# A change to a kernel

A Trainium2 kernel in raw Bass. Each change is traced through the code before it is run; then its result is given, and at the end why.

## The inputs

From the reference program:

~~~python
kernel_name = 'mk_perceiver_d1_seqx_r2_0635d6'
~~~

The reference program's inputs, by name, type and shape:

~~~text
x: float32 [32, 32, 1024]
ctx_512: float32 [32, 257, 256]
L0_xattn_Wq: float32 [1024, 1024]
L0_xattn_Wkv_expand: float32 [2048, 256]
L0_xattn_Wout: float32 [1024, 1024]
L0_attn_nu_log: float32 [128]
L0_attn_theta_log: float32 [128]
L0_attn_B_re: float32 [128, 1024]
L0_attn_B_im: float32 [128, 1024]
L0_attn_C_re: float32 [1024, 128]
L0_attn_C_im: float32 [1024, 128]
L0_attn_D: float32 [1024]
L0_ffn_in_gamma: float32 [1024]
L0_ffn_in_beta: float32 [1024]
L0_ffn_agg_w: float32 [1024, 1024]
L0_ffn_agg_b: float32 [1024]
L0_ffn_pn_gamma: float32 [1024]
L0_ffn_pn_beta: float32 [1024]
L0_ffn_d1_w: float32 [1024, 4096]
L0_ffn_d1_b: float32 [4096]
L0_ffn_d2_w: float32 [4096, 1024]
L0_ffn_d2_b: float32 [1024]
L0_ffn_bc_w: float32 [1024, 1024]
L0_ffn_bc_b: float32 [1024]
L0_ffn_gate_w: float32 [1024, 1024]
L0_ffn_gate_b: float32 [1024]
L0_ffn_out_gamma: float32 [1024]
L0_ffn_out_beta: float32 [1024]
~~~

## The kernel

This version passes the check below. Parts that the changes do not touch are left out, as marked.

~~~python
from contextlib import ExitStack
import concourse.bass as bass
from concourse import mybir
F32 = mybir.dt.float32
I32 = mybir.dt.int32
ALU = mybir.AluOpType
ACT = mybir.ActivationFunctionType
AX = mybir.AxisListType
P = 128
BANK = 512
TWO_PI = 6.283185307179586
MASKED = -1.0e38
LN_EPS = 1e-5
FFN_EPS = 1e-6
class Count:
    def __init__(self, sem):
        self.sem, self.n, self.term = sem, 0, 0
    def one(self, instruction, by=1):
        instruction.then_inc(self.sem, by)
        self.n += by
        return self.term + self.n
    def enter(self, turn, per_turn):
        self.start, self.per_turn, self.term = self.n, per_turn, turn * per_turn
    def leave(self, turns):
        assert self.n - self.start == self.per_turn, (self.n - self.start, self.per_turn)
        self.n, self.term = self.start + turns * self.per_turn, 0
def build(nc, x, xT, ctxT_d, wkT_d, wvT_d, wqT_d, woT_d, bT_d, cT_d, nu_log, theta_log, Dskip,
          in_gamma, in_beta, agg_w, agg_b, pn_gamma, pn_beta, d1_w, d1_b, d2_w, d2_b,
          bc_w, bc_b, gate_w, gate_b, out_gamma, out_beta, out):
    NB, SQ, D = x.shape
    L = 256
    HEADS = 16
    HD = D // HEADS
    KD, KL = D // P, L // P
    BT = P // SQ
    G = NB // BT
    TG = G // 2
    NST = nu_log.shape[0]
    HID = 4 * D
    NJ = 4
    W4 = D // NJ
    H4 = HID // NJ
    STEPS = 4
    assert SQ == 32 and P == NST and L == 2 * P and W4 == 256 and H4 == 2 * BANK and TG * P == BANK
    x_t = x.rearrange("b s d -> (b s) d").rearrange("(g p) d -> g p d", p=P)
    out_t = out.rearrange("b s d -> (b s) d").rearrange("(g p) d -> g p d", p=P)
    with ExitStack() as ctx:
        mem = ctx.enter_context(nc.sbuf_tensor("mem", [P, 53200], F32))
        ps = ctx.enter_context(nc.psum_tensor("ps", [P, 8 * BANK], F32))
        top = [0]
        def take(cols, at=None):
            lo = top[0] if at is None else at
            if at is None:
                top[0] += cols
            assert lo + cols <= 53200, lo + cols
            return mem[:, lo:lo + cols]
        def shaped(ap, **dims):
            return ap.rearrange("p (" + " ".join(dims) + ") -> p " + " ".join(dims), **dims)
        SLOT = 2 * D
        R_WQ = 0
        R_WKV = KD * D
        R_O = R_WKV + KL * 2 * D
        R_WO = R_O + G * D
        R_BC = R_WO + KD * D
        R_T = R_BC + 4 * D
# ... lines 66 to 78 left out
        R_U = R_T + 8 * D
# ... lines 80 to 83 left out
        QUAD, TOK = KD // 2, 2 * P
# ... lines 85 to 101 left out
        R_STATE = top[0]
        state = [shaped(take(2 * BT * 48), c=2, b=BT, t=48) for _ in range(2)]
        stmp = shaped(take(2 * P), c=2, b=BT, t=SQ)
        R_H = top[0]
        hT = shaped(take(2 * P), c=2, b=BT, t=SQ)
        R_SKIP = top[0]
# ... lines 108 to 140 left out
        ones = take(P)
        causal = take(SQ)
        group_mask = take(NJ)
        small = take(176)
        mvz = shaped(take(2 * G), g=G, c=2)
        zscale = take(G)
        zshift = take(G)
        mv8 = shaped(take(2 * G), g=G, c=2)
        veps8 = take(G)
        rs8 = take(G)
        power8 = take(G)
        tT = shaped(take(2 * P), c=2, m=P)
        ring = [take(SLOT, R_T + (1 + i) * SLOT) for i in range(3)]
        resident = [take(SLOT, R_WKV + i * SLOT) for i in range(2)] + [take(SLOT, R_O + i * SLOT) for i in range(4)] \
            + [take(SLOT, R_WO + i * SLOT) for i in range(4)] \
            + [take(SLOT, R_BC), take(SLOT, R_U + 6 * D), take(SLOT, R_BC + SLOT), take(SLOT, R_U + 2 * D)]
        bc_slot = resident[0:2] + resident[6:8]
        RING, RES = len(ring), len(resident)
        assert R_STATE + 2 * 2 * BT * 48 + 2 * P == R_U + 8 * D
        D1P = 2 * KD
        D2P = HID // P // 2
        PIECES = D1P + D2P
        assert (PIECES - RES) % RING == 0
        s6 = shaped(small[:, 0:12], a=2, c=6)
        mv = small[:, 12:14]
        veps = small[:, 14:15]
        rstd = small[:, 15:16]
        power = small[:, 16:17]
        mx = small[:, 17:33]
        rs = small[:, 33:49]
        ri = small[:, 49:65]
        ssm = small[:, 65:85]
        apow = shaped(small[:, 85:100], l=5, c=3)
        gam = small[:, 100:101]
        s6x = shaped(small[:, 160:172], a=2, c=6)
        mvx = small[:, 172:174]
        s6f = small[:, 101:107]
        s24 = shaped(small[:, 107:131], j=NJ, c=6)
        ssmk = small[:, 131:133]
        powers8 = small[:, 133:141]
        half = small[:, 141:142]
        scratch = small[:, 142:143]
        vz = small[:, 144:152]
        t_sum = [small[:, 152 + e:153 + e] for e in range(2)]
        t_nm = [small[:, 154 + e:155 + e] for e in range(2)]
        t_ssd = [small[:, 156 + e:157 + e] for e in range(2)]
        t_rs = [small[:, 158 + e:159 + e] for e in range(2)]
        x2_d = nc.dram_tensor("x2_spill", [G, P, D], F32, kind="Internal").ap()
        gate_d = nc.dram_tensor("gate_spill", [G, P, D], F32, kind="Internal").ap()
        def bank(i, cols=BANK):
            return ps[:, i * BANK:i * BANK + cols]
        TA, TB = bank(0), bank(1)
        def sem(name):
            return ctx.enter_context(nc.semaphore(name))
        const_ready = sem("const_ready")
        warm_ready = sem("warm_ready")
        ssm_in = sem("ssm_in")
        gam_ready = sem("gam_ready")
        ssm_pool = sem("ssm_pool")
        ssm_act = sem("ssm_act")
        ssm_arg = sem("ssm_arg")
        dve_chain = sem("dve_chain")
        pool_chain = sem("pool_chain")
        ctx_in = [sem(f"ctx_in{g}") for g in range(2)]
        wk_in = [sem(f"wk_in{h}") for h in range(4)]
        wv_in = sem("wv_in")
        xs_in = [sem(f"xs_in{g}") for g in range(2)]
        xT_in = [sem(f"xT_in{g}") for g in range(2)]
        wq_in = [sem(f"wq_in{q}") for q in range(4)]
        wo_in = sem("wo_in")
        b_in, c_in = sem("b_in"), sem("c_in")
        c_negated = sem("c_negated")
        state_zero = sem("state_zero")
        mean_diag, mean_full, xc_ready = sem("mean_diag"), sem("mean_full"), sem("xc_ready")
        v8_ready, rs_ready = sem("v8_ready"), sem("rs_ready")
        proj_full, proj_evac = sem("proj_full"), sem("proj_evac")
        wq_sums, x_sums = sem("wq_sums"), sem("x_sums")
        q_full, q_read = sem("q_full"), sem("q_read")
        first_copied = sem("first_copied")
        probs_zero = sem("probs_zero")
        x_loaded = sem("x_loaded")
        dskip_loaded = sem("dskip_loaded")
        a_full, a_free = sem("a_full"), sem("a_free")
        b_full, b_free = sem("b_full"), sem("b_free")
        var_ready = sem("var_ready")
        rstd_ready = sem("rstd_ready")
        o_full, o_evac = sem("o_full"), sem("o_evac")
        s_full, s_read = sem("s_full"), sem("s_read")
        shifted_ready = sem("shifted_ready")
        exp_ready = sem("exp_ready")
        pT_ready = sem("pT_ready")
        y_full, y_read = sem("y_full"), sem("y_read")
        x1n_ready = sem("x1n_ready")
        xd_ready = sem("xd_ready")
        bu_full, bu_evac = sem("bu_full"), sem("bu_evac")
        h_ready = sem("h_ready")
        c_full, c_read = sem("c_full"), sem("c_read")
        par_loaded = sem("par_loaded")
        gbias_loaded, dbias_loaded = sem("gbias_loaded"), sem("dbias_loaded")
        gw_loaded = sem("gw_loaded")
        slot_in = [sem(f"slot_in{i}") for i in range(RING)]
        slot_used = sem("slot_used")
        res_wkv, res_o, res_wo = sem("res_wkv"), sem("res_o"), sem("res_wo")
        res_one = {r: sem(f"res_one{r}") for r in range(9, RES)}
        zv_ready, zr_ready = sem("zv_ready"), sem("zr_ready")
        st_in, st_full = sem("st_in"), sem("st_full")
        tn_ready = sem("tn_ready")
        z_ready = sem("z_ready")
        hsum_ready, hid_ready = sem("hsum_ready"), sem("hid_ready")
        g_full, g_read = sem("g_full"), sem("g_read")
        tanh_ready = sem("tanh_ready")
        x2_stored = sem("x2_stored")
        agg_loaded, agg_full = sem("agg_loaded"), sem("agg_full")
        old_loaded, zx_loaded = sem("old_loaded"), sem("zx_loaded")
        pick_ready, hl_ready, cl_full = sem("pick_ready"), sem("hl_ready"), sem("cl_full")
        bc_in, bc_full = [sem(f"bc_in{i}") for i in range(4)], sem("bc_full")
        gate_stored = sem("gate_stored")
        gate_in, x2_in = ([sem(f"{name}{i}") for i in range(G)] for name in ("gate_in", "x2_in"))
        gamma_ready = sem("gamma_ready")
        bc_ready = sem("bc_ready")
        tail_in = sem("tail_in")
        bb_full, bb_read = sem("bb_full"), sem("bb_read")
        sum_ready, nm_ready, ssd_ready, rs_done, c_ready = (sem(n) for n in ("sum_ready", "nm_ready", "ssd_ready", "rs_done", "c_ready"))
        xb_full = sem("xb_full")
        fin_ready = sem("fin_ready")
        xd_half, bzero = sem("xd_half"), sem("bzero")
        zshift_ready = sem("zshift_ready")
        passed_dve, passed_pe = sem("passed_dve"), sem("passed_pe")
        out_done = sem("out_done")
        block = ctx.enter_context(nc.Block())
        K0, V0, K1, V1, PROJ = 0, KD, 2 * KD, 3 * KD, 4 * KD
        NP = KD // 2
        P1, P6, P7, P5, P2, P4, P3 = range(1, 8)
        U2, U3, C22, U4, C11, C21, C12 = range(1, 8)
        Q_END = 7 * 2 * NP
        def q_bank(p, product):
            return bank((1, 2, 3, 0)[(7 * p + product - P1) % 4], TOK)
        def score_bank(t, e):
            if t < TG:
                return bank(4 + 2 * (t // 2) + e)[:, t % 2 * TOK:(t % 2 + 1) * TOK]
            return bank((4 if t == TG + 1 else 6) + e, TOK)
        RESIDENT_Q = [2, 4, 5, 8, 9, 12, 14, 16, 18, 20, 22, 24, 27, 29]
        STREAMED_Q = [q for q in range(PIECES) if q not in RESIDENT_Q]
        AGG = KD // 2
        OLD = G - 2
        FIRST = [8, 42, 66, 96, 123]
        GAPS = [(2, 0, 1)] + [(2, 2, 1)] * (STEPS - 1)
        HID_A, HID_B = 11, 18
        def gates_after(step, q):
            first = FIRST[step] + sum(GAPS[step])
            return first + (q + 1) * (FIRST[step + 1] - first) // PIECES
        def half_done(step, q):
            u = gates_after(step, q)
            return divmod(u // KD - 1, 2) if u % KD == 0 and u != gates_after(step, q - 1) else None
        def used_to(step, q):
            assert q in STREAMED_Q
            return AGG - 1 + step * len(STREAMED_Q) + STREAMED_Q.index(q) + 1
        def piece_source(q):
            return d1_w[q] if q < D1P else d2_w[q - D1P]
        def as_piece(slot, q):
            return shaped(slot, j=NJ, n=BANK) if q < D1P else shaped(slot, j=2, n=D)
        @block.sync
        def _(sp):
            sp.dma_start(ctxT[0], ctxT_d[0]).then_inc(ctx_in[0], 16)
            sp.dma_start(x_all[:, 0:TG, :], x_t[0:TG].rearrange("g p d -> p g d")).then_inc(xs_in[0], 16)
            sp.dma_start(wvT, wvT_d).then_inc(wv_in, 16)
            sp.dma_start(xcT[0], xT[0]).then_inc(xT_in[0], 16)
            for q in range(2):
                sp.dma_start(wqT[:, q], wqT_d[q]).then_inc(wq_in[q], 16)
            sp.dma_start(x_all[:, TG:G, :], x_t[TG:G].rearrange("g p d -> p g d")).then_inc(xs_in[1], 16)
            for q in range(2, 4):
                sp.dma_start(wqT[:, q], wqT_d[q]).then_inc(wq_in[q], 16)
            sp.dma_start(xcT[1], xT[1]).then_inc(xT_in[1], 16)
            sp.dma_start(ctxT[1], ctxT_d[1]).then_inc(ctx_in[1], 16)
            for name, w in (("in_g", in_gamma), ("in_b", in_beta), ("agg_b", agg_b), ("pn_g", pn_gamma),
                            ("pn_b", pn_beta), ("d2_b", d2_b), ("bc_b", bc_b)):
                for j in range(NJ):
                    sp.dma_start(packed[name][32 * j:32 * j + 32, :],
                                 w[None, j * W4:(j + 1) * W4].broadcast_to([32, W4])).then_inc(par_loaded, 16)
            sp.wait_ge(q_full, Q_END)
            sp.dma_start(woT, woT_d).then_inc(wo_in, 16)
            sp.dma_start(bT, bT_d).then_inc(b_in, 16)
            sp.wait_ge(q_read, Q_END)
            sp.dma_start(dskip, Dskip[None, :].broadcast_to([P, D])).then_inc(dskip_loaded, 16)
            sp.wait_ge(proj_full, PROJ)
            sp.dma_start(cT, cT_d).then_inc(c_in, 16)
            def load_resident(r, signal):
                sp.dma_start(as_piece(resident[r], RESIDENT_Q[r]), piece_source(RESIDENT_Q[r])).then_inc(signal, 16)
            sp.wait_ge(s_full, G)
            sp.dma_start(x_in, x_t[0, :, :]).then_inc(x_loaded, 16)
            sp.dma_start(gate_bias, gate_b[None, :].broadcast_to([P, D])).then_inc(gbias_loaded, 16)
            sp.dma_start(shaped(ring[0], j=2, n=D), agg_w[0]).then_inc(slot_in[0], 16)
            def store_x2(g):
                sp.wait_ge(c_read, 2 * g + 3)
                sp.dma_start(x2_d[g, :, :], x2).then_inc(x2_stored, 16)
            def next_x(g):
                sp.wait_ge(y_read, 2 * g)
                sp.dma_start(x_in, x_t[g, :, :]).then_inc(x_loaded, 16)
            next_x(1)
            sp.wait_ge(o_full, 2 * G)
            for m in (1, 2):
                sp.dma_start(shaped(ring[m], j=2, n=D), agg_w[m]).then_inc(slot_in[m], 16)
            sp.dma_start(gw, gate_w).then_inc(gw_loaded, 16)
            for r in range(2):
                load_resident(r, res_wkv)
            for i in range(1, G // 2):
                next_x(2 * i)
                store_x2(2 * i - 2)
                next_x(2 * i + 1)
                store_x2(2 * i - 1)
                sp.wait_ge(y_full, 4 * i)
                load_resident(1 + i, res_o)
            sp.wait_ge(y_full, 2 * G)
            sp.dma_start(agg_last, agg_w[AGG - 1]).then_inc(agg_loaded, 16)
            load_resident(5, res_o)
            for r in (6, 7, 8):
                load_resident(r, res_wo)
            store_x2(G - 2)
            sp.wait_ge(xd_ready, G)
            for j in range(NJ):
                sp.dma_start(d1_bias[32 * j:32 * j + 32, :],
                             d1_b[None, j * H4:(j + 1) * H4].broadcast_to([32, H4])).then_inc(dbias_loaded, 16)
            sp.wait_ge(bu_full, G)
            load_resident(10, res_one[10])
            def load_bc(n):
                sp.dma_start(shaped(bc_slot[n], j=2, n=D), bc_w[n]).then_inc(bc_in[n], 16)
            m = AGG - 1
            for step in range(STEPS):
                for q in STREAMED_Q:
                    sp.wait_ge(slot_used, m - RING + 1)
                    sp.dma_start(as_piece(ring[m % RING], q), piece_source(q)).then_inc(slot_in[m % RING], 16)
                    m += 1
                    if step == 0 and q == 3:
                        sp.wait_ge(agg_full, 1)
                        load_resident(9, res_one[9])
                    if step == 0 and q == 15:
                        sp.wait_ge(h_ready, G)
                        load_resident(11, res_one[11])
                    if step == 0 and q == 7:
                        sp.wait_ge(c_full, 2 * G)
                        store_x2(G - 1)
                    if step == 0 and q == 21:
                        load_resident(12, res_one[12])
                    if step == 0 and q == 10:
                        sp.wait_ge(x2_stored, 16 * G)
                        sp.wait_ge(zv_ready, 2)
                        load_resident(13, res_one[13])
                    if step == STEPS - 1 and q == 10:
                        load_bc(0)
            for n in range(1, AGG):
                load_bc(n)
            sp.dma_start(t_gamma, out_gamma[None, :].broadcast_to([P, D])).then_inc(tail_in, 16)
            sp.dma_start(t_beta, out_beta[None, :].broadcast_to([P, D])).then_inc(tail_in, 16)
            def bring_back(t):
                if t < G - 1:
                    sp.wait_ge(gate_stored, 16 * (t + 2))
                    sp.dma_start(gate_back[:, t, :], gate_d[t, :, :]).then_inc(gate_in[t], 16)
                sp.dma_start(x_back[:, t, :], x2_d[t, :, :]).then_inc(x2_in[t], 16)
            for t in range(2):
                bring_back(t)
            sp.wait_ge(slot_used, used_to(STEPS - 1, PIECES - 1))
            for t in range(2, 4):
                bring_back(t)
            sp.wait_ge(bc_full, 1)
            for t in range(4, G):
                bring_back(t)
            for t in range(G):
                sp.wait_ge(fin_ready, 2 * t + 2)
                sp.dma_start(out_t[t, :, :], x_back[:, t, :]).then_inc(out_done, 16)
            sp.wait_ge(out_done, 16 * G)
        @block.gpsimd
        def _(pool):
            chain = Count(pool_chain)
            def then(instruction):
                pool.wait_ge(pool_chain, chain.one(instruction))
            def ones_where_zero(ap, base, pattern, fill=1.0):
                return nc.gpsimd.affine_select(out=ap, in_=ap, compare_op=ALU.not_equal, fill=fill, base=base,
                                               pattern=pattern, channel_multiplier=1)
            then(nc.gpsimd.memset(ident, 0.0))
            then(ones_where_zero(ident, 0, [[-1, P]]))
            then(nc.gpsimd.memset(power8, -0.5))
            nc.gpsimd.memset(ones, 1.0).then_inc(const_ready, 1)
            quad = shaped(probsT[:, 0, :], j=BT, k=SQ)
            then(nc.gpsimd.memset(quad, 0.0))
            then(nc.gpsimd.affine_select(out=quad, in_=quad, compare_op=ALU.is_ge, fill=MASKED, base=0,
                                         pattern=[[-SQ, BT], [-1, SQ]], channel_multiplier=1))
            for j in range(BT):
                then(nc.gpsimd.tensor_copy(causal[32 * j:32 * j + 32, :], quad[32 * j:32 * j + 32, j, :]))
            then(nc.gpsimd.memset(power, -0.5))
            then(nc.gpsimd.memset(powers8, -0.5))
            then(nc.gpsimd.memset(half, 0.5))
            nc.gpsimd.memset(group_mask, 0.0).then_inc(const_ready, 1)
            def power_of(dst, src, exponent):
                return nc.gpsimd.tensor_tensor(dst, src, exponent, ALU.pow)
            for g in range(2):
                tiles = slice(g * TG, (g + 1) * TG)
                pool.wait_ge(v8_ready, g + 1)
                power_of(rs8[:, tiles], veps8[:, tiles], power8[:, tiles]).then_inc(rs_ready, 1)
            pool.wait_ge(const_ready, 2)
# ... lines 440 to 449 left out
            def residual(g, xd=xd):
                pool.wait_ge(var_ready, g + 1)
                power_of(rstd, veps, power).then_inc(rstd_ready, 1)
                if xd is not xd_last and g:
                    pool.wait_ge(c_read, 2 * g + 1)
                if g == 0:
                    pool.wait_ge(dskip_loaded, 16)
                pool.wait_ge(x1n_ready, g + 1)
                nc.gpsimd.tensor_tensor(xd, x1n, dskip, ALU.mult).then_inc(xd_half, 1)
                pool.wait_ge(xd_half, g + 1)
                nc.gpsimd.tensor_tensor(xd, xd, x1, ALU.add).then_inc(xd_ready, 1)
# ... lines 461 to 473 left out
            def deviation(n):
                pool.wait_ge(var_ready, n)
                power_of(rstd, veps, power).then_inc(rstd_ready, 1)
# ... lines 477 to 496 left out
        def _(act):
            A = Count(a_free)
            def copy(dst, src):
                return nc.scalar.activation(dst, src, ACT.Copy)
            def bank_a(dst, src=None):
                act.wait_ge(a_full, A.term + A.n + 1)
                A.one(copy(dst, shaped(TA, k=4, n=P) if src is None else src))
            for h in range(4):
                act.dma_start(wkT[:, h], wkT_d[h]).then_inc(wk_in[h], 16)
            act.dma_start(ssm[:, 0:1], nu_log[:, None]).then_inc(ssm_in, 16)
            act.dma_start(ssm[:, 1:2], theta_log[:, None]).then_inc(ssm_in, 16)
            def projected(p, dst):
                act.wait_ge(proj_full, p + 1)
                copy(dst, bank(p % 3)).then_inc(proj_evac, 1)
            def keys(p):
                if p == K1:
                    act.wait_ge(s_full, TG)
                projected(p, kT[:, p % KD, :])
            def values(p):
                if p == V1:
                    act.wait_ge(o_full, 2 * TG)
                t, n = divmod(p % KD, 2)
                projected(p, v[:, t, n * BANK:(n + 1) * BANK])
            def first_product(p):
                act.wait_ge(q_full, 7 * p + P1)
                if p:
                    act.wait_ge(q_read, 7 * (p - 1) + C11)
                copy(q_first, q_bank(p, P1)).then_inc(first_copied, 1)
            def exponentials(t):
                act.wait_ge(shifted_ready, t + 1)
                if t % TG == 0:
                    act.wait_ge(rs_ready, t // TG + 1)
                nc.scalar.activation(soft[(t + 1) % 3], soft[(t + 1) % 3], ACT.Exp, scale=rs8[:, t:t + 1]).then_inc(exp_ready, 1)
            def attended(t):
                for n in range(2):
                    act.wait_ge(o_full, 2 * t + n + 1)
                    copy(oT[:, t, :, 64 * n:64 * n + 64], shaped(bank(4 + n), k=KD, t=64)).then_inc(o_evac, 1)
# ... lines 534 to 577 left out
            def bu(g):
                act.wait_ge(bu_full, g + 1)
                for c in range(2):
                    last = nc.scalar.activation(state[0][:, c, :, 16:16 + SQ],
                                                shaped(bank(6)[:, c * P:(c + 1) * P], b=BT, t=SQ),
                                                ACT.Copy, scale=gam)
                last.then_inc(bu_evac, 1)
# ... lines 585 to 596 left out
            def z_load(t, turned):
                act.wait_ge(b_full, turned)
                act.dma_start(zst, x2_d[t, :, :]).then_inc(zx_loaded, 16)
            def z_norm(t):
                act.wait_ge(zx_loaded, 16 * t + 16)
                act.wait_ge(zshift_ready, 1 if t < OLD else 2)
                nc.scalar.activation(zst, zst, ACT.Identity, scale=zscale[:, t:t + 1], bias=zshift[:, t:t + 1])\
                    .then_inc(z_ready, 1)
            def tanh(t, tile):
                act.wait_ge(g_read, 2 * t + 4)
                nc.scalar.activation(tile, tile, ACT.Tanh, scale=0.5).then_inc(tanh_ready, 1)
            def half_gate(step, q):
                t, n = half_done(step, q)
                if n == 0:
                    if t + 1 < G:
                        z_norm(t + 1)
                    return
                if t + 1 < G:
                    bank_a(zT[:, 0:4, :])
                if t + 2 < G:
                    z_load(t + 2, G + t + 2 + step + (1 if q >= HID_B else 0))
                tanh(t, gate_out)
                act.wait_ge(tanh_ready, t + 1)
                act.dma_start(gate_d[t, :, :], gate_out).then_inc(gate_stored, 16)
            def gelu(step, i):
                act.wait_ge(hsum_ready, 2 * step + i + 1)
                part = hid[:, i * BANK:(i + 1) * BANK]
                nc.scalar.activation(part, part, ACT.Gelu).then_inc(hid_ready, 1)
            def thought():
                bank_a(tT, shaped(TA[:, 0:2 * P], c=2, m=P))
# ... lines 627 to 662 left out
        def _(dve):
            chain = Count(dve_chain)
            B = Count(b_free)
            def then(instruction):
                dve.wait_ge(dve_chain, chain.one(instruction))
            def bank_b(dst, src=None):
                dve.wait_ge(b_full, B.term + B.n + 1)
                B.one(nc.vector.tensor_copy(dst, shaped(TB, k=4, n=P) if src is None else src))
            def settled():
                dve.sem_inc(passed_dve, 1)
            def norm(dst, src, n):
                dve.wait_ge(rstd_ready, n + 1)
                return nc.vector.tensor_scalar(dst, src, mv[:, 0:1], rstd, ALU.subtract, ALU.mult)
            col = [ssm[:, i:i + 1] for i in range(20)]
            ts, tt, stt = nc.vector.tensor_scalar, nc.vector.tensor_tensor, nc.vector.scalar_tensor_tensor
# ... lines 678 to 709 left out
            def tile_stats(t):
                if t % TG == 0:
                    dve.wait_ge(xs_in[t // TG], 16)
                for i in range(2):
                    ins = nc.vector.bn_stats(s6[:, i, :], x_all[:, t, i * BANK:(i + 1) * BANK])
                    chain.one(ins) if i == 0 else then(ins)
                settled()
                then(nc.vector.bn_aggr(mv8[:, t, :], s6))
            def mean_diagonals(g):
                tiles = slice(g * TG, (g + 1) * TG)
                ts(veps8[:, tiles], mv8[:, tiles, 1], LN_EPS, float(HD), ALU.add, ALU.mult).then_inc(v8_ready, 1)
                if g:
                    dve.wait_ge(mean_full, g)
                for t in range(TG):
                    last = ts(diag[:, t, :], ident, mv8[:, g * TG + t, 0:1], None, ALU.mult)
                last.then_inc(mean_diag, 1)
            def centre(g, ks):
                dve.wait_ge(mean_full, g + 1)
                dve.wait_ge(xT_in[g], 16)
                for k in ks:
                    tt(xcT[g][:, k, :], xcT[g][:, k, :], bank((3, 6)[g]), ALU.subtract).then_inc(xc_ready, 1)
            def wq_s12(p):
                w, (s1, s2, s4) = wqT[:, p], wq_sum[p]
                dve.wait_ge(wq_in[p], 16)
                tt(s1, w[:, lo, P:2 * P], w[:, hi, P:2 * P], ALU.add).then_inc(wq_sums, 1)
                dve.wait_ge(wq_sums, 4 * p + 1)
                tt(s2, s1, w[:, lo, 0:P], ALU.subtract).then_inc(wq_sums, 1)
            def wq_s34(p):
                w, (s1, s2, s4) = wqT[:, p], wq_sum[p]
                tt(w[:, lo, P:2 * P], w[:, lo, 0:P], w[:, lo, P:2 * P], ALU.subtract).then_inc(wq_sums, 1)
                dve.wait_ge(wq_sums, 4 * p + 2)
                tt(s4, w[:, hi, 0:P], s2, ALU.subtract).then_inc(wq_sums, 1)
            def x_t1(g):
                dve.wait_ge(xc_ready, KD * (g + 1))
                if g:
                    dve.wait_ge(q_full, 7 * (NP - 1) + P1)
                tt(x_sum[g][0], xcT[g][:, lo, late], xcT[g][:, lo, early], ALU.subtract).then_inc(x_sums, 1)
            def x_t2(g):
                dve.wait_ge(x_sums, 4 * g + 1)
                if g:
                    dve.wait_ge(q_full, 7 * (NP - 1) + P7)
                tt(x_sum[g][1], xcT[g][:, hi, late], x_sum[g][0], ALU.subtract).then_inc(x_sums, 1)
            def x_t3(g):
                tt(xcT[g][:, lo, late], xcT[g][:, hi, late], xcT[g][:, lo, late], ALU.subtract).then_inc(x_sums, 1)
            def x_t4(g):
                dve.wait_ge(x_sums, 4 * g + 2)
                if g:
                    dve.wait_ge(q_full, 7 * (NP - 1) + P2)
                tt(x_sum[g][2], xcT[g][:, hi, early], x_sum[g][1], ALU.subtract).then_inc(x_sums, 1)
            def u2(p):
                dve.wait_ge(first_copied, p + 1)
                dve.wait_ge(q_full, 7 * p + P6)
                if p:
                    dve.wait_ge(q_read, 7 * p)
                tt(q_u2, q_first, q_bank(p, P6), ALU.add).then_inc(q_read, 1)
            def u3(p):
                dve.wait_ge(q_full, 7 * p + P7)
                dve.wait_ge(q_read, 7 * p + U2)
                tt(q_u3, q_u2, q_bank(p, P7), ALU.add).then_inc(q_read, 1)
            def quarter22(p):
                dve.wait_ge(q_full, 7 * p + P5)
                dve.wait_ge(q_read, 7 * p + U3)
                tt(qT[:, NP + p % NP, late], q_u3, q_bank(p, P5), ALU.add).then_inc(q_read, 1)
            def u4(p):
                tt(q_u2, q_u2, q_bank(p, P5), ALU.add).then_inc(q_read, 1)
            def quarter11(p):
                dve.wait_ge(q_full, 7 * p + P2)
                tt(qT[:, p % NP, early], q_first, q_bank(p, P2), ALU.add).then_inc(q_read, 1)
            def quarter21(p):
                dve.wait_ge(q_full, 7 * p + P4)
                tt(qT[:, NP + p % NP, early], q_u3, q_bank(p, P4), ALU.add).then_inc(q_read, 1)
            def quarter12(p):
                dve.wait_ge(q_full, 7 * p + P3)
                dve.wait_ge(q_read, 7 * p + U4)
                tt(qT[:, p % NP, late], q_u2, q_bank(p, P3), ALU.add).then_inc(q_read, 1)
            def shifted(t):
                dve.wait_ge(s_full, t + 2 - t % 2 if t < TG else t + 1)
                sc = soft[(t + 1) % 3]
                if t >= 3:
                    dve.wait_ge(pT_ready, t - 2)
                mask = causal[:, None, :].broadcast_to([P, HEADS // 2, SQ])
                for e in range(2):
                    ins = tt(sc[:, e::2, :], shaped(score_bank(t, e), h=HEADS // 2, k=SQ), mask, ALU.add)
                    chain.one(ins) if e == 0 else ins.then_inc(s_read, 1)
                dve.wait_ge(s_read, t + 1)
                then(nc.vector.reduce_max(mx, sc, axis=AX.X))
                tt(sc, sc, mx[:, :, None].broadcast_to([P, HEADS, SQ]), ALU.subtract)\
                    .then_inc(shifted_ready, 1)
            def weights(t):
                sc = soft[(t + 1) % 3]
                dve.wait_ge(exp_ready, t + 1)
                then(nc.vector.reduce_sum(rs, sc, axis=AX.X))
                then(nc.vector.reciprocal(ri, rs))
                then(tt(sc, sc, ri[:, :, None].broadcast_to([P, HEADS, SQ]), ALU.mult))
            def turned_weights(t):
                sc = soft[(t + 1) % 3]
                if t == 0:
                    dve.wait_ge(probs_zero, 1)
                if t:
                    dve.wait_ge(o_full, 2 * t)
                for j in range(BT):
                    r = slice(32 * j, 32 * j + 32)
                    last = nc.vector.transpose(probsT[r, :, 32 * j:32 * j + SQ], sc[r].rearrange("p h k -> p (h k)"))
                last.then_inc(pT_ready, 1)
# ... lines 814 to 913 left out
            def residual(g, n):
# ... lines 915 to 924 left out
                if n == 0:
                    chain.one(ins)
                    return
                then(ins)
                settled()
# ... lines 930 to 933 left out
            def level(l):
                s, src, dst = 2 ** l, state[l % 2], state[(l + 1) % 2]
                a, b, nb = (apow[:, l, i:i + 1] for i in range(3))
                now, old = slice(16, 16 + SQ), slice(16 - s, 16 - s + SQ)
                to = dst[:, :, :, now] if l < 4 else hT
                then(stt(stmp.rearrange("p c b t -> p (c b) t"),
                         src.rearrange("p c b t -> p (c b) t")[:, :, old], a,
                         src.rearrange("p c b t -> p (c b) t")[:, :, now], ALU.mult, ALU.add))
                chain.one(stt(to[:, 0], src[:, 1, :, old], nb, stmp[:, 0], ALU.mult, ALU.add))
                ins = stt(to[:, 1], src[:, 0, :, old], b, stmp[:, 1], ALU.mult, ALU.add)
                then(ins) if l < 4 else ins.then_inc(h_ready, 1)
            def recurrence(g):
                dve.wait_ge(bu_evac, g + 2)
                for l in range(5):
                    level(l)
            def last_weights():
                nc.vector.memset(last_weight[:, 0, SQ - 1:SQ], 1.0)
                then(nc.vector.memset(last_weight[:, 1, SQ - 1:SQ], 0.0))
                for l in range(5):
                    s = 2 ** l
                    near, far = slice(SQ - s, SQ), slice(SQ - 2 * s, SQ - s)
                    a, b, nb = (apow[:, l, i:i + 1] for i in range(3))
                    re, im = last_weight[:, 0], last_weight[:, 1]
                    then(ts(last_weight[:, :, far], last_weight[:, :, near], a, None, ALU.mult))
                    chain.one(stt(re[:, far], im[:, near], nb, re[:, far], ALU.mult, ALU.add))
                    then(stt(im[:, far], re[:, near], b, im[:, far], ALU.mult, ALU.add))
            def last_state():
                dve.wait_ge(bu_evac, G + 1)
                u = state[0].rearrange("p c b t -> p (c b) t")[:, :, 16:16 + SQ]
                shape = [P, 2, 2 * BT, SQ]
                then(tt(last_product, u[:, None, :, :].broadcast_to(shape),
                        last_weight[:, :, None, :].broadcast_to(shape), ALU.mult))
                then(nc.vector.reduce_sum(last_sum.rearrange("p w c b -> p (w c b)"),
                                          last_product.rearrange("p w m t -> p (w m) t"), axis=AX.X))
                new = slice(NB - BT, NB)
                tt(h_last[:, 0, new], last_sum[:, 0, 0], last_sum[:, 1, 1], ALU.subtract).then_inc(hl_ready, 1)
                tt(h_last[:, 1, new], last_sum[:, 0, 1], last_sum[:, 1, 0], ALU.add).then_inc(hl_ready, 1)
            def add_half(g, n, xd, at):
                h = slice(n * BANK, (n + 1) * BANK)
                dve.wait_ge(c_full, 2 * g + n + 1)
                tt(x2[:, h], xd[:, h], bank(at + n), ALU.add).then_inc(c_read, 1)
            def state_stats(g):
                dve.wait_ge(c_read, 2 * g + 3)
                settled()
                for i in range(2):
                    ins = nc.vector.bn_stats(s6x[:, i, :], x2[:, i * BANK:(i + 1) * BANK])
                    chain.one(ins) if i == 0 else then(ins)
                settled()
                then(nc.vector.bn_aggr(mvx, s6x))
                chain.one(nc.vector.tensor_copy(mvz[:, g, :], mvx))
            def add_states(g, first):
                dve.wait_ge(xd_ready, g + 1)
                if not first:
                    dve.wait_ge(x2_stored, 16 * g)
                for n in range(2):
                    add_half(g, n, xd, 4)
                state_stats(g)
            def z_variances(lo, hi):
                dve.wait_ge(dve_chain, chain.n)
                ts(vz[:, lo:hi], mvz[:, lo:hi, 1], LN_EPS, None, ALU.add).then_inc(zv_ready, 1)
            def z_shifts(lo, hi, n):
                dve.wait_ge(zr_ready, n)
                then(tt(zshift[:, lo:hi], mvz[:, lo:hi, 0], zscale[:, lo:hi], ALU.mult))
                ts(zshift[:, lo:hi], zshift[:, lo:hi], -1.0, None, ALU.mult).then_inc(zshift_ready, 1)
# ... lines 998 to 1037 left out
            def row_stats(src, factor, eps):
                then(nc.vector.bn_stats(s6f, src))
                st_n.one(tt(s24, s6f[:, None, :].broadcast_to([P, NJ, 6]),
                            group_mask[:, :, None].broadcast_to([P, NJ, 6]), ALU.mult))
                dve.wait_ge(st_full, st_n.n)
                settled()
                then(nc.vector.bn_aggr(mv, bank(7)[:, 0:24]))
                ts(veps, mv[:, 1:2], factor, eps, ALU.mult, ALU.add).then_inc(var_ready, 1)
            def row_norm(src, gamma, beta, n):
                then(stt(tn, src, mv[:, 0:1], gamma, ALU.subtract, ALU.mult))
                dve.wait_ge(rstd_ready, n + 1)
                stt(tn, tn, rstd, beta, ALU.mult, ALU.add).then_inc(tn_ready, 1)
# ... lines 1050 to 1060 left out
            def gate_sum(t, n):
                h = slice(n * BANK, (n + 1) * BANK)
                to = gate_out if t < G - 1 else gate_back[:, t, :]
                dve.wait_ge(g_full, 2 * t + n + 1)
                if n == 0 and t < G - 1:
                    dve.wait_ge(gate_stored, 16 * t + 16)
                tt(to[:, h], bank(4 + n), gate_bias[:, h], ALU.add).then_inc(g_read, 1)
            def hidden_sum(step, i):
                h = slice(i * BANK, (i + 1) * BANK)
                dve.wait_ge(slot_used, used_to(step, (i + 1) * KD - 1))
                tt(hid[:, h], bank(2 + i), d1_bias[:, h], ALU.add).then_inc(hsum_ready, 1)
            def half_gate(step, q):
                t, n = half_done(step, q)
                gate_sum(t, n)
                if n and t + 1 < G:
                    bank_b(zT[:, 4:8, :])
            dve.wait_ge(gbias_loaded, 16)
# ... lines 1078 to 1111 left out
            def gated(t, n):
                h = slice(n * BANK, (n + 1) * BANK)
                if n == 0:
                    dve.wait_ge(gate_in[t], 16) if t < G - 1 else dve.wait_ge(tanh_ready, G)
                dve.wait_ge(bb_full, 2 * t + n + 1)
                stt(gate_back[:, t, h], gate_back[:, t, h], 1.0, bank(2 + 2 * (t % 2) + n), ALU.add, ALU.mult)\
                    .then_inc(bb_read, 1)
            def summed(t):
                dve.wait_ge(x2_in[t], 16)
                dve.wait_ge(bb_read, 2 * t + 2)
                if t >= 2:
                    dve.wait_ge(nm_ready, t - 1)
                stt(gate_back[:, t, :], x_back[:, t, :], zscale[:, t:t + 1], gate_back[:, t, :], ALU.mult, ALU.add,
                    accum_out=t_sum[t % 2]).then_inc(sum_ready, 1)
            def minus_mean(t):
                dve.wait_ge(sum_ready, t + 1)
                if t >= 2:
                    dve.wait_ge(ssd_ready, t - 1)
                    dve.wait_ge(c_ready, t - 1)
                ts(t_nm[t % 2], t_sum[t % 2], -1.0 / D, None, ALU.mult).then_inc(nm_ready, 1)
            def centred(t):
                dve.wait_ge(nm_ready, t + 1)
                if t >= 2:
                    dve.wait_ge(fin_ready, 2 * t - 2)
                stt(t_c[t % 2], gate_back[:, t, :], t_nm[t % 2], t_gamma, ALU.add, ALU.mult).then_inc(c_ready, 1)
            def finish(t):
                dve.wait_ge(rs_done, t + 1)
                dve.wait_ge(c_ready, t + 1)
                for n in range(2):
                    h = slice(n * BANK, (n + 1) * BANK)
                    dve.wait_ge(xb_full, 2 * t + n + 1)
                    stt(x_back[:, t, h], t_c[t % 2][:, h], t_rs[t % 2], bank((0, 6)[t % 2] + n), ALU.mult, ALU.add)\
                        .then_inc(fin_ready, 1)
# ... lines 1145 to 1161 left out
        def _(pe):
            A, B = Count(a_full), Count(b_full)
            def four(fulls, free, dst, blocks):
                if not (isinstance(fulls.term, int) and fulls.term + fulls.n == 0):
                    pe.wait_ge(free, fulls.term + fulls.n)
                for i, b in enumerate(blocks):
                    last = nc.tensor.transpose(dst[:, i * P:(i + 1) * P], b, ident)
                fulls.one(last)
            def bank_a(*blocks):
                four(A, a_free, TA, blocks)
            def bank_b(*blocks):
                four(B, b_free, TB, blocks)
            def cols(ap, *ks):
                return [ap[:, k * P:(k + 1) * P] for k in ks]
            def product(dst, lhsTs, rhss):
                for k, (l, r) in enumerate(zip(lhsTs, rhss)):
                    last = nc.tensor.matmul(dst, l, r, start=(k == 0), stop=(k == len(lhsTs) - 1))
                return last
            def free_bank(p):
                if p >= 3:
                    pe.wait_ge(proj_evac, p - 2)
            def keys(p):
                c, g = p % KD, p // K1
                if c % 2 == 0:
                    pe.wait_ge(wk_in[c // 2], 16)
                if c == 0:
                    pe.wait_ge(ctx_in[g], 16)
                free_bank(p)
                product(bank(p % 3), [wkT[:, c // 2, k, (c % 2) * P:(c % 2 + 1) * P] for k in range(KL)],
                        [ctxT[g][:, k, :] for k in range(KL)]).then_inc(proj_full, 1)
            def values(p):
                t, n = divmod(p % KD, 2)
                g = p // V1
                if p == V0:
                    pe.wait_ge(wv_in, 16)
                free_bank(p)
                product(bank(p % 3), [ctxT[g][:, k, t * P:(t + 1) * P] for k in range(KL)],
                        [wvT[:, k, n * BANK:(n + 1) * BANK] for k in range(KL)]).then_inc(proj_full, 1)
            def quarter_product(to, w, xs):
                for k in range(QUAD):
                    last = nc.tensor.matmul(to, w[:, k, :], xs[:, k, :], start=k == 0, stop=k == QUAD - 1)
                last.then_inc(q_full, 1)
            def q1(p):
                c, g = p % NP, p // NP
                if g == 0:
                    pe.wait_ge(wq_in[c], 16)
                if c == 0:
                    pe.wait_ge(xc_ready, KD * g + QUAD)
                pe.wait_ge(q_read, 7 * (p - 1) + U4) if p else pe.wait_ge(proj_evac, K1 - 2)
                quarter_product(q_bank(p, P1), wqT[:, c, lo, 0:P], xcT[g][:, lo, early])
            def q6(p):
                c, g = p % NP, p // NP
                pe.wait_ge(wq_sums, 4 * c + 2)
                pe.wait_ge(x_sums, 4 * g + 2)
                pe.wait_ge(q_read, 7 * (p - 1) + C11) if p else pe.wait_ge(proj_evac, K1 - 1)
                quarter_product(q_bank(p, P6), wq_sum[c][1], x_sum[g][1])
            def q7(p):
                c, g = p % NP, p // NP
                pe.wait_ge(wq_sums, 4 * c + 3)
                pe.wait_ge(x_sums, 4 * g + 3)
                if p:
                    pe.wait_ge(q_read, 7 * (p - 1) + C21)
                quarter_product(q_bank(p, P7), wqT[:, c, lo, P:2 * P], xcT[g][:, lo, late])
            def q5(p):
                c, g = p % NP, p // NP
                pe.wait_ge(q_read, 7 * (p - 1) + C12) if p else pe.wait_ge(proj_evac, K1)
                quarter_product(q_bank(p, P5), wq_sum[c][0], x_sum[g][0])
            def q2(p):
                c, g = p % NP, p // NP
                pe.wait_ge(first_copied, p + 1)
                quarter_product(q_bank(p, P2), wqT[:, c, hi, 0:P], xcT[g][:, hi, early])
            def q4(p):
                c, g = p % NP, p // NP
                pe.wait_ge(x_sums, 4 * g + 4)
                pe.wait_ge(q_read, 7 * p + U2)
                quarter_product(q_bank(p, P4), wqT[:, c, hi, P:2 * P], x_sum[g][2])
            def q3(p):
                c, g = p % NP, p // NP
                pe.wait_ge(wq_sums, 4 * c + 4)
                pe.wait_ge(q_read, 7 * p + U3)
                quarter_product(q_bank(p, P3), wq_sum[c][2], xcT[g][:, hi, late])
            def means(g):
                pe.wait_ge(mean_diag, g + 1)
                nc.tensor.matmul(bank((3, 6)[g]), ones, diag.rearrange("p t n -> p (t n)"), start=True, stop=True)\
                    .then_inc(mean_full, 1)
            def score(t, cs=range(KD)):
                for c in cs:
                    pe.wait_ge(q_read, 7 * (NP * (t // TG) + c % NP + 1))
                    if t >= TG:
                        pe.wait_ge(proj_evac, K1 + c + 1)
                    for e in range(2):
                        for j in range(BT):
                            r, q = slice(64 * e, 64 * e + HD), slice(t % TG * P + 32 * j, t % TG * P + 32 * j + SQ)
                            last = nc.tensor.matmul(score_bank(t, e)[32 * j:32 * j + SQ, c * SQ:(c + 1) * SQ],
                                                    qT[r, c, q], kT[r, c, q], start=True, stop=True)
                    if c == KD - 1:
                        last.then_inc(s_full, 1)
            def score_all(c):
                for t in range(TG):
                    score(t, [c])
            def weighted(t):
                pe.wait_ge(pT_ready, t + 1)
                pe.wait_ge(proj_evac, (V0 if t < TG else V1) + 2 * (t % TG) + 2)
                if t:
                    pe.wait_ge(o_evac, 2 * t)
# ... lines 1267 to 1289 left out
            def rest(p):
                q5(p)
                q2(p)
                q4(p)
                q3(p)
# ... lines 1295 to 1355 left out
            def project(g, n, ks=range(KD)):
                if n == 0 and ks[0] == 0:
                    pe.wait_ge(o_evac, 2 * g + 2)
                if g and ks[0] == 0:
                    pe.wait_ge(y_read, 2 * g - 1 + n)
                for k in ks:
                    last = nc.tensor.matmul(bank(2 + n), oT[:, g, k, :], woT[:, k, n * BANK:(n + 1) * BANK],
                                            start=(k == 0), stop=(k == KD - 1))
                if ks[-1] == KD - 1:
                    last.then_inc(y_full, 1)
# ... lines 1366 to 1406 left out
            def transpose_x1n(g):
                pe.wait_ge(x1n_ready, g + 1)
                bank_a(*cols(x1n, 0, 1, 2, 3))
                bank_b(*cols(x1n, 4, 5, 6, 7))
            def inputs(g):
                pe.wait_ge(bu_evac, g + 1)
                for c in range(2):
                    for k in range(KD):
                        if c == 0 and k == 0:
                            pe.wait_ge(a_free, A.n)
                        if c == 0 and k == 4:
                            pe.wait_ge(b_free, B.n)
                        last = nc.tensor.matmul(bank(6)[:, c * P:(c + 1) * P], bT[:, c, k, :], x1nT[:, k, :],
                                                start=(k == 0), stop=(k == KD - 1))
                last.then_inc(bu_full, 1)
            def outputs(g, first, at=4):
                pe.wait_ge(h_ready, g + 1)
                for n in range(2):
                    if not first:
                        pe.wait_ge(c_read, 2 * g + n)
                    product(bank(at + n), [hT[:, c].rearrange("p b t -> p (b t)") for c in range(2)],
                            [cT[:, c, n * BANK:(n + 1) * BANK] for c in range(2)]).then_inc(c_full, 1)
# ... lines 1429 to 1449 left out
            def z_transposes(t):
                pe.wait_ge(z_ready, t + 1)
                bank_a(*cols(zst, 0, 1, 2, 3))
                bank_b(*cols(zst, 4, 5, 6, 7))
                turned[t] = (A.n, B.n)
            def gates(count):
                for _ in range(count):
                    t, u = divmod(gate_next[0], 2 * KD)
                    n, k = divmod(u, KD)
                    gate_next[0] += 1
                    if u == 0:
# ... lines 1461 to 1468 left out
                    if k == KD - 1:
                        last.then_inc(g_full, 1)
                    if u == 2 * KD - 1 and t + 1 < G:
                        z_transposes(t + 1)
            def stats(n):
                pe.wait_ge(st_in, n)
                nc.tensor.matmul(bank(7)[:, 0:24], same_row, small[:, 107:131], start=True, stop=True)\
                    .then_inc(st_full, 1)
            def transposed_thought(n):
                pe.wait_ge(tn_ready, n)
                bank_a(*cols(tn, 0, 1))
                return A.n
            def streamed(m):
                pe.wait_ge(slot_in[m % RING], 16 * (m // RING + 1))
            def rows_product(n, chunks):
                for c in range(2):
                    k = 2 * n + c
                    for j in range(NJ):
                        last = nc.tensor.matmul(bank(6)[32 * j:32 * j + 32, 0:W4],
                                                tT[:, k % 2, 32 * (k // 2):32 * (k // 2) + 32],
                                                chunks[:, c, j * W4:(j + 1) * W4],
                                                start=(k == 0), stop=(k == KD - 1))
                return last
            def last_tokens():
                def rows(j):
                    return bank(6)[32 * j:32 * j + 32, 0:W4]
                pe.wait_ge(pick_ready, 1)
                pe.wait_ge(bu_evac, G + 1)
# ... lines 1497 to 1527 left out
            for step in range(STEPS):
# ... lines 1529 to 1536 left out
                for q in range(PIECES):
# ... lines 1538 to 1545 left out
                    if q in RESIDENT_Q:
                        if step == 0 and q in arrival:
                            pe.wait_ge(*arrival[q])
                        piece = as_piece(resident[RESIDENT_Q.index(q)], q)
                    else:
                        streamed(m)
                        piece = as_piece(ring[m % RING], q)
                        m += 1
                    if q < D1P:
                        i, k = divmod(q, KD)
                        if step == 0 and k == 0:
                            pe.wait_ge(c_read, 2 * G + i)
                        for j in range(NJ):
                            last = nc.tensor.matmul(bank(2 + i)[32 * j:32 * j + 32, :],
                                                    tT[:, k % 2, 32 * (k // 2):32 * (k // 2) + 32],
                                                    piece[:, j, :], start=(k == 0), stop=(k == KD - 1))
                    else:
                        c, jp = divmod(q - D1P, 2)
                        if c == 0 and jp == 0:
                            pe.wait_ge(a_free, first_half)
                        if c == H4 // P // 2 and jp == 0:
                            pe.wait_ge(b_free, second_half)
                        for jj in range(2):
                            j = 2 * jp + jj
                            for n in range(NJ):
                                last = nc.tensor.matmul(bank(6)[32 * n:32 * n + 32, 0:W4],
                                                        hidT[:, c, 32 * j:32 * j + 32],
                                                        piece[:, jj, n * W4:(n + 1) * W4],
                                                        start=(c == 0 and j == 0), stop=(q == PIECES - 1 and jj == 1))
                    if q not in RESIDENT_Q:
                        used.one(last)
                    gates(gates_after(step, q) - gates_after(step, q - 1))
            gates(2)
            turned_thought = transposed_thought(STEPS + 2)
# ... lines 1580 to 1588 left out
            def broadcast(t):
                for n in range(2):
                    if t >= 2:
                        pe.wait_ge(bb_read, 2 * t - 3 + n)
                    nc.tensor.matmul(bank(2 + 2 * (t % 2) + n), spread[:, t, :],
                                     bcast.rearrange("p j n -> p (j n)")[:, n * BANK:(n + 1) * BANK],
                                     start=True, stop=True).then_inc(bb_full, 1)
            def skipped(t):
                pe.wait_ge(x2_in[t], 16)
                for n in range(2):
                    h = slice(n * BANK, (n + 1) * BANK)
                    if t >= 2:
                        pe.wait_ge(fin_ready, 2 * t - 3 + n)
                    to = bank((0, 6)[t % 2] + n)
                    nc.tensor.matmul(to, ident, x_back[:, t, h], start=True, stop=False)
                    nc.tensor.matmul(to, ident, t_beta[:, h], start=False, stop=True).then_inc(xb_full, 1)
# ... lines 1605 to 1612 left out
_LAID = ["L0_attn_nu_log", "L0_attn_theta_log", "L0_attn_D",
# ... lines 1614 to 1616 left out
def kernel(**inputs):
# ... lines 1618 to 1626 left out
    def rows(w, *split):
        return w.reshape(-1, 128, *split)
    laid = {
        "x": x,
# ... lines 1631 to 1648 left out
    for name, a in laid.items():
        a = _np.ascontiguousarray(a)
        arrays[f"in_{name}_dram"] = a
        args.append(nc.dram_tensor(f"in_{name}_dram", a.shape, _mybir.dt.from_np(a.dtype), kind="ExternalInput").ap())
    args.append(nc.dram_tensor("out_0_dram", x.shape, _mybir.dt.float32, kind="ExternalOutput").ap())
    build(nc, *args)
    r = _run(nc, [arrays], core_ids=[0])
    return r.results[0]["out_0_dram"]
~~~

## The check

Each version is built for the chip and then run in the instruction-level simulator with its race detector on. The run must end, and the outputs must be finite and agree with the reference within bounds. A version can fail by a data race, a semaphore race, a deadlock, NaN or inf, wrong values, a read of memory that it has not written, or a refusal by the build. The simulator fills memory that was never written with NaN and refuses most reads of bytes that still belong to an earlier tile.

## Change 1, to the kernel above

~~~diff
--- before.py
+++ after.py
@@ -283,7 +283,7 @@
         STREAMED_Q = [q for q in range(PIECES) if q not in RESIDENT_Q]
         AGG = KD // 2
         OLD = G - 2
-        FIRST = [8, 42, 66, 96, 123]
+        FIRST = [8, 46, 70, 94, 123]
         GAPS = [(2, 0, 1)] + [(2, 2, 1)] * (STEPS - 1)
         HID_A, HID_B = 11, 18
         def gates_after(step, q):
~~~

### Trace

1. The single hunk changes `FIRST` from `[8, 42, 66, 96, 123]` to `[8, 46, 70, 94, 123]`. Through `gates_after` and `half_done` it moves gate matmuls among pieces, which touches banks 4 and 5, TA/TB, `zT`, and `g_full`, `g_read`, `z_ready`, `a_full`/`a_free`, `b_full`/`b_free` and `gate_stored`. No allocation, operand shape or dtype changes.

2. Constants. `W4 == 256` gives D = 1024 and KD = 8. `TG * P == BANK` gives TG = 4 and G = 8. PIECES = 16 + 16 = 32, with 14 resident and 18 streamed. Gate units number 2·8·8 = 128. `GAPS` sums to 3 for step 0 and to 5 afterwards.

3. Step 0: does `half_done` miss a multiple of 8 now that 35 units are spread over 32 pieces? The count is 11 + (q+1)·35//32. Double increments fall at q+1 = 11 (21 to 23), 22 (33 to 35) and 32 (44 to 46). The multiples are met at q+1 = 5 (16), 12 (24), 20 (32) and 27 (40). None is jumped, so the faster rate itself closes here.

4. Step 1: the base is 46 + 5 = 51, and the last piece reaches 70. At q = 0 the value is 51 + 19//32 = 51. The multiples met by pieces are 56 and 64. Is 48 met anywhere? It lies between 46 and 51, inside the gap. `half_done` tests only `u = gates_after(step, q)`, and no q gives 48. The old values ran from 47 to 66 and met 48 at q = 1.

5. Step 2: base 75, end 94; pieces meet 80 and 88, while 72 lies in the gap 70 to 75. Step 3: base 99, end 123; pieces meet 104, 112 and 120, while 96 lies in the gap 94 to 99. The old gaps 42 to 47, 66 to 71 and 96 to 101 contained no multiple strictly after their start, and 96 itself was met by q = 31 of step 2. Three halves therefore lose their `half_done`: 48 = (2,1), 72 = (4,0) and 96 = (5,1).

6. Does PE still make those halves? `gates(count)` runs on `gate_next`, independently of `half_done`. At `k == KD - 1` it does `last.then_inc(g_full, 1)`, and at `u == 2 * KD - 1` it calls `z_transposes(t + 1)`. Unit 47 is t = 2, u = 15, so PE issues `z_transposes(3)` within the step 1 gap. Its `z_ready` wait of 4 comes from `z_norm(3)` at half (2,0), count 40, which still happens.

7. Who drains TA and TB after that? ACT's copy `bank_a(zT[:, 0:4, :])` and DVE's `bank_b(zT[:, 4:8, :])` are inside their `half_gate` functions, and both start with `t, n = half_done(step, q)`. With no q for (2,1), neither copy is issued through that path. The calling loops are left out; the printed helpers take `(step, q)` and offer no other entry for a half in a gap.

8. Consequence on TA. `four` waits `pe.wait_ge(free, fulls.term + fulls.n)` before each new block. PE has incremented `a_full` once for `z_transposes(3)`. ACT's next printed use is `thought()`, whose `bank_a` waits for the next ordinal of `a_full`; the z block satisfies it, so ACT copies z data into `tT`. That one `a_free` lets PE's `transposed_thought` write TA. PE's later consumption of that thought requires the following `a_free`, since it returns `A.n`.

9. Can ACT supply that next increment? After the thought it goes to `gelu`, which waits `hsum_ready`. `hidden_sum` on DVE waits `slot_used` at `used_to(step, 7)`, which needs PE's D1 pieces of this step, and those sit behind the thought. PE waits for ACT, ACT for DVE, and DVE for PE. The exact wait between `transposed_thought` and the pieces is in left-out lines, but its returned count has no other use.

10. The same holds on TB: `b_free` stays one short, so the next gates of tile 3, which depend on `turned[t] = (A.n, B.n)`, also have no drain. (5,1) would lose another pair of drains. `g_read` loses three increments, and `gate_stored` loses the stores of tiles 2 and 5, so SP's `gate_stored` ≥ 16·(t+2) for late t could never be met. This shortage alone stops SP even if the earlier cycle were avoided.

11. Other places: `z_load` thresholds `G + t + 2 + step + ...` count b blocks, and the surviving halves keep their steps. `used_to` and the SP ring do not involve `FIRST`. Neither adds an earlier fault.

12. Weighing: shifted ordinals would also give wrong data in `tT`, but the run must end before values are compared. The missing `a_free`, `b_free` and `gate_stored` increments occur on every schedule. An unseen builder assertion is possible but not supported by printed lines. The forecast is a hang, beginning around step 1 when 48 falls in the gap.

Verdict before the run: it deadlocks (chance of passing: 3 in 100).

### Result

The version deadlocked.

~~~text
DeadlockException: Deadlock detected!
simulate(): machine quiescent with 10 timeline(s) still parked — deadlock:
  Core 0: DVE waits for PE, PE waits for DVE.
  Core 0: DVE is stuck at I-2052 (TensorTensor, kernel.py:1071): slot_used (Sem173) is 21 and must be >= 26. PE I-4678 (Matmult, kernel.py:1559) would add 1, but comes 20 instructions after I-4656, where PE is stuck; 53 more instructions would add to it.
  Core 0: PE is stuck at I-4656 (EventSemaphore, just before kernel.py:1467): b_free (Sem147) is 12 and must be >= 13. DVE I-2059 (TensorCopy, kernel.py:670) would add 1, but comes 4 instructions after I-2052, where DVE is stuck; 5 more instructions would add to it.
  Core 0: PL is stuck at I-514 (TensorTensor, kernel.py:434): var_ready (Sem148) is 11 and must be >= 12. DVE I-2074 (TensorScalarPtr, kernel.py:1045) would add 1, but comes 12 instructions after I-2052, where DVE is stuck; 1 more instruction would add to it.
  Core 0: ACT is stuck at I-829 (Activation, kernel.py:624): hsum_ready (Sem188) is 2 and must be >= 3. DVE I-2052 (TensorTensor, kernel.py:1071) would add 1, but DVE is stuck at it; 5 more instructions would add to it.
  Core 0: SP is stuck at I-209 (DMACopy, k
~~~

## Trying a fix

Steps 4 to 8 and 10 found this fault. PE stuck at `b_free` 12, needing 13, is step 10's missing drain for tile 3; DVE stuck at `slot_used` 21, needing 26, waits for PE's step 1 pieces. A repair can bring halves 48, 72 and 96 into pieces; shorter `GAPS` do this and keep `FIRST`.

~~~diff
--- before.py
+++ after.py
@@ -285,5 +285,5 @@
         OLD = G - 2
         FIRST = [8, 46, 70, 94, 123]
-        GAPS = [(2, 0, 1)] + [(2, 2, 1)] * (STEPS - 1)
+        GAPS = [(2, 0, 1)] + [(1, 0, 0)] * (STEPS - 1)
         HID_A, HID_B = 11, 18
         def gates_after(step, q):
~~~

The later bases become 47, 71 and 95, so 48, 72 and 96 each fall at `q = 1`. At most 28 units go over 32 pieces, so no multiple is jumped, and the `z_load` counts match the blocks turned. The risk is in left-out lines: an order near `HID_A` or `HID_B`, or a wait that relied on gates in the gap. A zero entry already occurs in step 0, so a pass is likely. Chance of passing: 85 in 100.

The patched version passed the check.

The pass confirms that halves 48, 72 and 96 are drained again once pieces meet them; the patched version was not run on a chip. It cures the fault and keeps `FIRST`, but gives up twelve gate units in the later gaps. "At most 28 units go over 32 pieces" holds for the later steps: step 0 has 35. `half_done` still tests for equality, so another `FIRST` can miss a multiple in a gap or a jump.

## Why change 1 failed

PE counts gate units in `gate_next` wherever they run, while ACT and DVE learn of a half finished at a count from 16 to 120 only from `half_done`, which sees the count after a piece. Each multiple of `KD` from 16 to 120 must therefore be the count after some piece; 8 and 128 are reached outside the pieces. The old boundaries kept every such multiple out of the gaps.

The code decides this: the awaited increments sit behind the waits, so a chip would hang too.

The trace in hindsight. Steps 4 and 5 decided it. Step 7 supplied the missing drains, and step 10 named TB and tile 3's gates, the wait reported.

Step 9 is false in "PE waits for ACT": ACT does wait on `hsum_ready`, but PE waits for DVE directly. Step 8's stall on "the following `a_free`" is not where PE stopped; its misdirected copy into `tT` fits the report but is unconfirmed. Steps 8 and 9 leaned on left-out lines, as did the use of `turned`.

Step 10's later shortage on `gate_stored` was not reached. In the patched version pieces meet all three halves, so that second fault is absent there.

To carry over. When interleave boundaries move, list every multiple that triggers a consumer's work and check that a tested value reaches it, both in the gaps between ranges and where the rate skips a value.
